# A change to a kernel

A Trainium2 kernel in raw Bass. Each change is traced through the code before it is run; then its result is given, and at the end why.

## The inputs

From the reference program:

~~~python
kernel_name = 'mk_flamingo_gated_d1_seqx_r4_e6a9f2'
~~~

The reference program's inputs, by name, type and shape:

~~~text
x: float32 [4, 512, 256]
ctx_1024: float32 [4, 1024, 256]
g_xattn: float32 [1]
g_ffn: float32 [1]
L0_xattn_cos: float32 [1024, 32]
L0_xattn_sin: float32 [1024, 32]
L0_xattn_ln_lat_g: float32 [256]
L0_xattn_ln_lat_b: float32 [256]
L0_xattn_ln_ctx_g: float32 [256]
L0_xattn_ln_ctx_b: float32 [256]
L0_xattn_Wq: float32 [256, 1024]
L0_xattn_Wkv: float32 [256, 2048]
L0_xattn_Wo: float32 [1024, 256]
L0_xattn_bo: float32 [256]
L0_ffn_w1: float32 [4, 256, 1024]
L0_ffn_b1: float32 [4, 1024]
L0_ffn_w2: float32 [4, 1024, 256]
L0_ffn_b2: float32 [4, 256]
L0_ffn_wr: float32 [256, 4]
L0_ffn_br: float32 [4]
~~~

## The kernel

This version passes the check below. Parts that the changes do not touch are left out, as marked.

~~~python
from contextlib import ExitStack
import concourse.bass as bass
from concourse import mybir
ALU = mybir.AluOpType
ACT = mybir.ActivationFunctionType
F32 = mybir.dt.float32
F32R = mybir.dt.float32r
EPS = 1e-5
CLIP = 11.0
EXP_LOW, EXP_HIGH = 1.6701700790245659e-05, 59874.14171519782
def flamingo_kernel(nc, x, ctx_in, g_xattn, g_ffn, cos, sin, lat_g, lat_b, ctx_g, ctx_b, w_q, w_kv, w_o, b_o,
                    w_1, b_1, w_2, b_2, w_r, b_r, out):
    P = 128
    B, N, D = x.shape
    S = ctx_in.shape[1]
    INNER = w_q.shape[1]
    HALF = cos.shape[1]
    DH = 2 * HALF
    E, _, HID = w_1.shape
    KT = D // P
    UNITS = INNER // (4 * DH)
    UW = 4 * DH
    ST = S // P
    NT = N // P
    CH = 4
    STEPS = 2 * CH
    BS = UNITS * STEPS
    PAIRS = 2 * UNITS
    MT = HID // P
    EARLY = (B - 1) * NT
    TS = 256
    SLOT_TILES = (2 * EARLY * P) // TS + E - 1
    JOBS = SLOT_TILES + E
    assert (P, KT, ST, NT, STEPS, DH, N) == (128, 2, 8, 4, ST, 64, 512)
    with ExitStack() as stack:
        def sb(name, shape, dt=F32):
            return stack.enter_context(nc.sbuf_tensor(name, [P] + shape, dt))
        def ps(name, width):
            return stack.enter_context(nc.psum_tensor(name, [P, width], F32))
        def sem(name):
            return stack.enter_context(nc.semaphore(name))
# ... lines 42 to 61 left out
        acc = sb("acc", [2, 2 * N])
        xacc = sb("xacc", [B * NT, D])
        k_raw = sb("k_raw", [UW])
        rot_c = sb("rot_c", [UW])
# ... lines 66 to 144 left out
        xs_d = nc.dram_tensor("slots_x", [SLOT_TILES * TS, D], F32)
        ys_d = nc.dram_tensor("slots_y", [SLOT_TILES * TS, D], F32)
# ... lines 147 to 170 left out
        l_st = sem("l_st")
# ... lines 172 to 206 left out
        wo_mm = sem("wo_mm")
        wo_out = sem("wo_out")
# ... lines 209 to 264 left out
        def step_no(b, u, s):
            return b * BS + (u * STEPS + s)
        def tile_no(b, t):
            return b * ST + t
        def kv_no(b, u, t):
            return b * BS + (u * ST + t)
        def pair_no(b, p):
            return b * PAIRS + p
        QH = N // 2
        TURN = BS - ST - 6
        NORM, SCALE, LOAD = TURN - 1, TURN - 2, TURN - 4
        L_TURN = TURN + ST
        L_AGG, L_NORM = SCALE - NT - 1, SCALE
        def wait(eng, semaphore, count):
            if not (isinstance(count, int) and count <= 0):
                eng.wait_ge(semaphore, count)
        def k_part(u, t, part):
            return kst[:, u % 2, :, part, t * P:(t + 1) * P]
        HALVES = 2 * B
        EH = EARLY // 2
        R_NORM, R_TURN = STEPS + 1, STEPS + 2
        R_RANK = R_TURN + EH + 1
        LATE_TILE = 4
        PIECE = 2
        PIECES = 4
        def piece_raw(piece):
            return wraw[:, (piece % 2) * 1024:(piece % 2 + 1) * 1024]
        def piece_of(piece, part):
            at = (piece // 2) * 4096 + part * 2048 + (piece % 2) * 1024
            return big[0][:, at:at + 1024]
        def x_row(j):
            return (rows, more)[j // 4 % 2][:, j % 4, :]
        def y_row(n):
            if n < 8:
                return x_row(n)
            if n < 16:
                return acc[:, (n - 8) // 4, (n - 8) % 4 * D:((n - 8) % 4 + 1) * D]
            if n < 20:
                return lat_r[:, n - 16, :]
            return (w_raw[:, n - 20, :] if n < 22 else l_aff[:, n - 22, :])
        def raw_of(job, half):
            store = wraw if job % 2 else pall
            return store[:, half * 2048:(half + 1) * 2048]
        def w_of(job, half, part):
            at = half * 4096 + part * 2048
            return big[job % 2][:, at:at + 2048]
        def attention(eng, before, step):
            before()
            for s in range(STEPS):
                step(0, 0, s, False)
            with eng.Fori(0, B - 1) as b:
                for u in range(1, UNITS + 1):
                    for s in range(STEPS):
                        step(b + u // UNITS, u % UNITS, s, False)
            for u in range(1, UNITS):
                for s in range(STEPS):
                    step(B - 1, u, s, True)
        SLOTS = ST + 3
        def is_first(b, u):
            return isinstance(b, int) and b == 0 and u == 0
        def next_unit(b, u):
            return (b, u + 1) if u + 1 < UNITS else (b + 1, 0)
        def next_pair(b, p):
            return (b, p + 1) if p + 1 < PAIRS else (b + 1, 0)
        block = stack.enter_context(nc.Block())
        @block.sync
        def _(sp):
            def bcast(v):
                return v.rearrange("(a n) -> a n", a=1).to_broadcast([P, v.shape[0]])
            def load_ctx(b, t):
                wait(sp, c_tr, tile_no(b, t) - 3)
                src = ctx_in[b] if isinstance(b, int) else ctx_in[bass.ds(b, 1)].rearrange("a s d -> (a s) d")
                sp.dma_start(rows[:, t % 4, :], src[t * P:(t + 1) * P, :]).then_inc(ld_ctx[t % 4], 16)
            def load_wq(b, u):
                if isinstance(b, int) and b * UNITS + u == 1:
                    sp.wait_ge(wq_ready, 1)
                wait(sp, wo_ready, b * UNITS + u - 1)
                sp.dma_start(w_raw[:], w_q[:, u * UW:(u + 1) * UW].rearrange("(k p) n -> p k n", p=P)).then_inc(ld_wq, 16)
            def load_wo(b, u, last):
                if last and u == UNITS - 1:
                    sp.wait_ge(wo_ready, b * UNITS + u)
                else:
# ... lines 347 to 352 left out
            def load_wkv(u):
                for k in range(KT):
                    sp.dma_start(wkv_raw[:, u, k], w_kv[k * P:(k + 1) * P, :].rearrange("p (w n) -> p w n", w=2)
                                 [:, :, u * UW:(u + 1) * UW]).then_inc(ld_w[u], 16)
            def before():
                load_ctx(0, 0)
                load_ctx(0, 1)
                load_wkv(0)
                load_ctx(0, 2)
                sp.dma_start(cosb[:], cos.rearrange("(t p) c -> p t c", p=P)).then_inc(ld_rope, 16)
                sp.dma_start(sinb[:, :, 1, :], sin.rearrange("(t p) c -> p t c", p=P)).then_inc(ld_rope, 16)
                load_ctx(0, 3)
                sp.dma_start(xacc[:, 0:NT, :], x[0].rearrange("(a p) d -> p a d", p=P)).then_inc(ld_x[0], 16)
                load_wq(0, 0)
                for u in range(1, UNITS):
                    load_wkv(u)
                    load_ctx(0, 3 + u)
                for t in range(3 + UNITS, ST):
                    load_ctx(0, t)
                sp.dma_start(gates2[:, 0:1], bcast(g_xattn)).then_inc(ld_small, 16)
                sp.dma_start(gates2[:, 1:2], bcast(g_ffn)).then_inc(ld_small, 16)
                sp.dma_start(bo_b[:], bcast(b_o)).then_inc(ld_bo, 16)
                sp.dma_start(brb[:], bcast(b_r)).then_inc(ld_small, 16)
                with nc.allow_non_contiguous_dma(reason="small vectors of the experts"):
                    sp.dma_start(b1t[:], b_1.rearrange("e (m p) -> p (e m)", p=P)).then_inc(ld_small, 16)
                    sp.dma_start(wrt[:], w_r.rearrange("(k p) e -> p k e", p=P)).then_inc(ld_small, 16)
                for t in range(1, B):
                    sp.dma_start(xacc[:, t * NT:(t + 1) * NT, :], x[t].rearrange("(a p) d -> p a d", p=P)).then_inc(ld_x[1], 16)
            def step(b, u, s, last):
                if s == 0:
                    nb, nu = next_unit(b, u)
                    if not (last and u == UNITS - 1):
                        load_wq(nb, nu)
                if s == 4:
                    load_wo(b, u, last)
                i = u * STEPS + s
                if not last and 0 <= i - LOAD < ST:
                    load_ctx(b + 1, i - LOAD)
                if last and i == STEPS:
                    sp.wait_ge(zeroed, 1)
                    sp.dma_start(xs_d[:].rearrange("(t p) d -> p t d", p=P),
                                 zeros.unsqueeze(1).to_broadcast([P, SLOT_TILES * TS // P, D])).then_inc(slots_clear, 16)
                if last and u == UNITS - 1:
                    if s == 1:
                        sp.wait_ge(r_owned, 1)
                        expert[0] = sp.value_load(owner[0:1, 0:1], min_val=0, max_val=E - 1)
                    for piece, at in enumerate((1, 1, 4, 5)):
                        if s == at:
                            load_piece(piece, expert[0])
                    if s == 5:
                        load_slots(0)
                        load_slots(1)
            expert = [None]
            def load_piece(piece, e):
                sp.wait_ge(pv_done, (B - 1) * BS + BS - STEPS)
                wait(sp, p_ready, piece - 1)
                k = (1, 4)[piece // 2]
                src = (w_1, w_2)[piece // 2][bass.ds(e, 1)].rearrange("b (a k p) n -> a p (b k) n", a=2, p=P)
                sp.dma_start(piece_raw(piece).rearrange("p (k n) -> p k n", k=k), src[piece % 2]).then_inc(ld_p[piece % 2], 16)
            def load_slots(k):
                for i in range(3):
                    sp.wait_ge(scattered[i], 16 * 8)
                wait(sp, s_tr, k - 1)
                sp.dma_start(x_slots[:, k % 2], xs_d[k * TS:(k + 1) * TS, :].rearrange("(i p) d -> p i d", p=P)
                             ).then_inc(ld_slot[k % 2], 16)
            def load_weights(job):
                if job < SLOT_TILES:
                    e = sp.value_load(owner[0:1, job:job + 1], min_val=0, max_val=E - 1)
                    views = (w_1[bass.ds(e, 1)].rearrange("b (k p) n -> p (b k) n", p=P),
                             w_2[bass.ds(e, 1)].rearrange("b (m p) n -> p (b m) n", p=P))
                else:
                    e = job - SLOT_TILES
                    views = (w_1[e].rearrange("(k p) n -> p k n", p=P), w_2[e].rearrange("(m p) n -> p m n", p=P))
                for half in range(2):
                    if job == 1 and half == 0:
                        sp.wait_ge(p_ready, PIECES)
                    elif job < 3:
                        sp.wait_ge(den_ready if job == 2 else pv_done, B * (PAIRS if job == 2 else BS))
                    else:
                        sp.wait_ge(w_ready[half], job - 2)
                    sp.dma_start(raw_of(job, half).rearrange("p (k n) -> p k n", k=views[half].shape[1]),
                                 views[half]).then_inc(f_ldw[job % 2][half], 16)
            def store_slots(k):
                sp.wait_ge(y_copied, k + 1)
                sp.dma_start(ys_d[k * TS:(k + 1) * TS, :].rearrange("(i p) d -> p i d", p=P),
                             y_st[:, k % 2, :].rearrange("p (i d) -> p i d", i=2)).then_inc(y_stored[k % 2], 16)
            attention(sp, before, step)
            load_weights(1)
            load_weights(2)
            sp.wait_ge(den_ready, B * PAIRS)
            sp.dma_start(b2b, b_2.rearrange("(a e) n -> a e n", a=1).to_broadcast([P, E, D])).then_inc(ld_b2, 16)
            for k in range(SLOT_TILES):
                if k:
                    store_slots(k - 1)
                    load_weights(k + 2)
                if k + 2 < SLOT_TILES:
                    load_slots(k + 2)
            store_slots(SLOT_TILES - 1)
            load_weights(JOBS - 2)
            load_weights(JOBS - 1)
            for t in range(B - 1):
                sp.wait_ge(fin, t + 1)
                sp.dma_start(out[t].rearrange("(a p) d -> p a d", p=P), xacc[:, t * NT:(t + 1) * NT, :]).then_inc(stored, 16)
            for i in range(NT):
                sp.wait_ge(y_out, (E - 1) * NT + i + 1)
                sp.dma_start(out[B - 1][i * P:(i + 1) * P, :], xacc[:, EARLY + i, :]).then_inc(stored, 16)
            sp.wait_ge(stored, 16 * (B - 1 + NT))
        @block.gpsimd
        def _(pool):
            g = nc.gpsimd
            def ctx_scale(b, t):
                pool.wait_ge(c_ag, tile_no(b, t) + 1)
                g.tensor_tensor(c_rs[:, t % 4, 0:1], c_mv[:, t % 4, 1:2], eps[:, 0:1], ALU.add).then_inc(c_e1, 1)
                pool.wait_ge(c_e1, tile_no(b, t) + 1)
                g.tensor_tensor(c_rs[:, t % 4, 1:2], c_rs[:, t % 4, 0:1], mhalf[:, 0:1], ALU.pow).then_inc(c_rstd, 1)
            def lat_scale(b):
                pool.wait_ge(l_ag, b * NT + NT)
                v = l_mv[:, :, 1]
                e1, r, w, e2 = (l_rs[:, i, :] for i in range(4))
                n = [b * 6]
                def chain(ins):
                    n[0] = n[0] + 1
                    ins.then_inc(l_ch, 1)
                    pool.wait_ge(l_ch, n[0])
                chain(g.tensor_tensor(e1, v, eps[:, 0:NT], ALU.add))
                chain(g.tensor_tensor(r, e1, mhalf[:, 0:NT], ALU.pow))
# ... lines 479 to 483 left out
            def wq_low(b, u):
                pool.wait_ge(wq_high, b * UNITS + u + 1)
                g.tensor_tensor(wq[:, 1], w_raw[:], wq[:, 0].bitcast(F32), ALU.subtract).then_inc(wq_ready, 1)
            def wo_low(b, u):
                pool.wait_ge(wo_high, b * UNITS + u + 1)
                g.tensor_tensor(wo[:, 1], w_raw[:], wo[:, 0].bitcast(F32), ALU.subtract).then_inc(wo_ready, 1)
            def rotate(b, u, t):
                n = kv_no(b, u, t)
                kh = k_raw[:].rearrange("p (h a c) -> p h a c", h=4, a=2)
                pool.wait_ge(kraw_out, n + 1)
                g.tensor_tensor(rot_s[:].rearrange("p (h a c) -> p h a c", h=4, a=2), kh[:, :, ::-1, :],
                                sinb[:, t].unsqueeze(1).to_broadcast([P, 4, 2, HALF]), ALU.mult).then_inc(rot2, 1)
                pool.wait_ge(rot1, n + 1)
                pool.wait_ge(rot2, n + 1)
                g.tensor_tensor(k_rot[:], rot_c[:], rot_s[:], ALU.add).then_inc(rot, 1)
            def rows_scale(lo, hi):
                pool.wait_ge(f_kept, hi // NT)
                n = hi - lo
                g.tensor_tensor(f_rs[:, 0, lo:hi], f_mv[:, lo:hi, 1], eps[:, 0:1].to_broadcast([P, n]), ALU.add).then_inc(f_eps, 1)
                pool.wait_ge(f_eps, 1 if lo == 0 else 2)
                g.tensor_tensor(f_rs[:, 1, lo:hi], f_rs[:, 0, lo:hi], mhalf[:, 0:1].to_broadcast([P, n]),
                                ALU.pow).then_inc(f_rstd, 1)
            def piece_low(piece):
                pool.wait_ge(p_high, piece + 1)
                g.tensor_tensor(piece_of(piece, 1), piece_raw(piece), piece_of(piece, 0).bitcast(F32),
                                ALU.subtract).then_inc(p_ready, 1)
            def scatter(n):
                j, r = (n // 2 + 4) % EARLY, n % 2
                if n == 0:
                    pool.wait_ge(r_routed, 1)
                    pool.wait_ge(slots_clear, 16)
                    pool.wait_ge(f_norm, EARLY)
                if n == 16:
                    pool.wait_ge(f_again, 4)
                g.indirect_dma_start(xs_d[:], bass.IndirectOffsetOnAxis(ap=route[:, r, j:j + 1], axis=0),
                                     x_row(j) if n < 16 else more[:, j, :], None,
                                     bounds_check=SLOT_TILES * TS - 1, oob_is_err=False).then_inc(scattered[n // 8], 16)
            def gather(n):
                if n == 0:
                    pool.wait_ge(y_stored[0], 16 * ((SLOT_TILES + 1) // 2))
                    pool.wait_ge(y_stored[1], 16 * (SLOT_TILES // 2))
                    pool.wait_ge(h_mm, SLOT_TILES * MT)
                j, r = n // 2, n % 2
                g.indirect_dma_start(y_row(n), None, ys_d[:],
                                     bass.IndirectOffsetOnAxis(ap=route[:, r, j:j + 1], axis=0),
                                     bounds_check=SLOT_TILES * TS - 1, oob_is_err=False).then_inc(gathered[n // 6], 16)
            def w_low(job, chunk):
                half, c = chunk // 4, chunk % 4
                cols = slice(c * 512, (c + 1) * 512)
                pool.wait_ge(w_high[half], (job - 1) * 4 + c + 1)
                low = g.tensor_tensor(w_of(job, half, 1)[:, cols], raw_of(job, half)[:, cols],
                                      w_of(job, half, 0)[:, cols].bitcast(F32), ALU.subtract)
                if c == 3:
                    low.then_inc(w_ready[half], 1)
            def before():
                g.memset(ident[:], 0.0).then_inc(const, 1)
                g.memset(mhalf[:], -0.5).then_inc(const, 1)
                g.memset(eps[:], EPS).then_inc(const, 1)
                g.memset(ones[:], 1.0).then_inc(const, 1)
                pool.wait_ge(const, 4)
                g.affine_select(out=ident[:], in_=ident[:], compare_op=ALU.not_equal, fill=1.0, base=0,
                                pattern=[[-1, P]], channel_multiplier=1).then_inc(const, 1)
                g.affine_select(out=tri[:], in_=ones[:], compare_op=ALU.is_gt, fill=0.0, base=0,
                                pattern=[[1, P]], channel_multiplier=-1).then_inc(const2, 1)
                g.iota(index[:], pattern=[[1, 16]], base=0, channel_multiplier=0,
                       allow_small_or_imprecise_dtypes=True).then_inc(const2, 1)
                g.iota(spans[:], pattern=[[TS, 6]], base=0, channel_multiplier=0,
                       allow_small_or_imprecise_dtypes=True).then_inc(const2, 1)
                for t in range(SLOTS):
                    if t < ST:
                        ctx_scale(0, t)
                    if t == 3:
                        pool.wait_ge(const, 6)
                    if 0 <= t - 3 < ST:
                        rotate(0, 0, t - 3)
                    if t == 3:
                        lat_scale(0)
                    if t == 5:
                        wq_low(0, 0)
            def step(b, u, s, last):
                i = u * STEPS + s
                make = not (last and u == UNITS - 1)
                if last and R_RANK + 3 <= i < R_RANK + 7:
                    for n in range(2):
                        scatter((i - R_RANK - 3) * 2 + n)
                if make:
                    rotate(*next_unit(b, u), s)
                if s == 3 and make:
                    wq_low(*next_unit(b, u))
                if s == 7:
                    wo_low(b, u)
                if not last and 0 <= i - SCALE < ST:
                    ctx_scale(b + 1, i - SCALE)
                if not last and i == L_NORM - 1:
                    lat_scale(b + 1)
                if last and i == STEPS:
                    pool.wait_ge(c_ready, B * ST)
                    g.memset(zeros, 0.0).then_inc(zeroed, 1)
                    rows_scale(0, EARLY)
                if last and R_RANK + 7 <= i < R_RANK + 10:
                    lo, hi = ((8, 14), (14, 20), (20, 24))[i - R_RANK - 7]
                    for n in range(lo, hi):
                        scatter(n)
                if last and u == UNITS - 1 and PIECE <= s < PIECE + PIECES:
                    piece_low(s - PIECE)
            attention(pool, before, step)
            for job in range(1, JOBS):
                for chunk in range(2 * 4):
                    w_low(job, chunk)
                    if job == 3 and chunk == 0:
                        rows_scale(EARLY, B * NT)
                    if SLOT_TILES < job and chunk == 3:
                        for n in range(8):
                            gather((job - SLOT_TILES - 1) * 8 + n)
        @block.scalar
        def _(act):
            a = nc.scalar
            def bcast(v):
                return v.rearrange("(a n) -> a n", a=1).to_broadcast([P, v.shape[0]])
            def k_split(b, u, t):
                act.wait_ge(k_tr, kv_no(b, u, t) + 1)
                a.activation(k_part(u, t, 0), tr[:, 0:UW].rearrange("p (j s) -> p j s", j=2), ACT.Copy).then_inc(k_out, 1)
            def kv_evac(b, u, t):
                act.wait_ge(kv_ready, kv_no(b, u, t) + 1)
                wait(act, rot, kv_no(b, u, t))
                a.activation(k_raw[:], kv[:, 0:UW], ACT.Copy).then_inc(kraw_out, 1)
                a.activation(val[:, u % 2, t, :], kv[:, UW:2 * UW], ACT.Copy).then_inc(kv_out, 1)
            def ctx_affine(b, t, bank, high=True):
                act.wait_ge(c_tr, tile_no(b, t) + 1)
                wait(act, c_ready, tile_no(b, t))
                for dst in ((ctx_t[:, 0, :, t * P:(t + 1) * P], c_aff) if high else (c_aff,)):
                    for k in range(KT):
                        last = a.activation(dst[:, k, :], bank[:, k * P:(k + 1) * P], ACT.Identity,
                                            scale=affine[:, 2, k:k + 1], bias=affine[:, 3, k:k + 1])
                last.then_inc(c_affd, 1)
            def lat_affine(b, hf, bank):
                act.wait_ge(l_tr, b * 2 + hf + 1)
# ... lines 621 to 626 left out
            def o_round(b, p):
                act.wait_ge(o_norm, pair_no(b, p) + 1)
                a.activation(o_sp[:, 0, p % 2, :], recip[:], ACT.Copy).then_inc(o_high, 1)
# ... lines 630 to 635 left out
            def wq_round(b, u):
                act.wait_ge(ld_wq, (b * UNITS + u + 1) * 16)
                a.activation(wq[:, 0], w_raw[:], ACT.Copy).then_inc(wq_high, 1)
            def wo_round(b, u):
                act.wait_ge(ld_wo, (b * UNITS + u + 1) * 64)
                a.activation(wo[:, 0], w_raw[:], ACT.Copy).then_inc(wo_high, 1)
            def q_round(b, p):
                act.wait_ge(q_mm, pair_no(b, p) + 1)
                a.activation(q_sp[:, p % 2, 0, :], mi[:], ACT.Copy).then_inc(q_high, 1)
# ... lines 645 to 658 left out
            def slots_round(k):
                act.wait_ge(s_tr, k + 1)
                a.activation(x_k[:, k % 2, 0], tr[:].rearrange("p (k n) -> p k n", k=KT), ACT.Copy).then_inc(s_high, 1)
# ... lines 662 to 669 left out
            def piece_round(piece):
                act.wait_ge(ld_p[piece % 2], 16 * (piece // 2 + 1))
                a.activation(piece_of(piece, 0), piece_raw(piece), ACT.Copy).then_inc(p_high, 1)
            def before():
                for i, v in enumerate((lat_g, lat_b, ctx_g, ctx_b)):
                    act.dma_start(affine_raw[i * KT:(i + 1) * KT, :], v.rearrange("(k p) -> k p", p=P)).then_inc(ld_aff, 16)
                wkv_round(0)
                act.wait_ge(aff_turned, 1)
                a.activation(affine[:].rearrange("p v k -> p (v k)"), mi[:, 0:4 * KT], ACT.Copy).then_inc(aff_ready, 1)
                act.wait_ge(aff_ready, 1)
                for t in range(SLOTS):
                    if 0 <= t - 3 < ST:
                        kv_evac(0, 0, t - 3)
                    if 0 <= t - 4 < ST - 1:
                        k_split(0, 0, t - 4)
                    if 0 <= t - 1 < ST:
                        ctx_affine(0, t - 1, sc[0][:, ((t - 1) % 2) * N:((t - 1) % 2 + 1) * N], high=False)
                    if t == 4:
                        wq_round(0, 0)
                    if t in (5, 6):
                        lat_affine(0, t - 5, sc[1][:, (t - 5) * N:(t - 4) * N])
                    if t == 7:
                        q_round(0, 0)
                    if t in (3, 5, 7):
                        wkv_round(t // 2)
            def step(b, u, s, last):
                i = u * STEPS + s
                p, c = u * 2 + s // CH, s % CH
                make = not (last and u == UNITS - 1)
                exps(b, u, s, 0)
                exps(b, u, s, 1)
                if make:
                    kv_evac(*next_unit(b, u), s)
                if s == 0:
                    k_split(b, u, ST - 1)
                elif make:
                    k_split(*next_unit(b, u), s - 1)
                if c == 1 and not (is_first(b, u) and s == 1):
                    o_round(*((b, p - 1) if p else (b - 1, PAIRS - 1)))
                if s == 3 and make:
                    wq_round(*next_unit(b, u))
                if s == 7:
                    wo_round(b, u)
                if is_first(b, u) and s == 4:
                    act.wait_ge(ld_small, 16 * 5)
                    a.activation(gates2[:, 2:4], gates2[:, 0:2], ACT.Tanh).then_inc(tanh_ready, 1)
                if not last and 0 <= i - TURN < ST:
                    ctx_affine(b + 1, i - TURN, tr)
                if not last and 0 <= i - L_TURN < 2:
                    lat_affine(b + 1, i - L_TURN, tr)
                if c == 1 and not (last and p == PAIRS - 1):
                    q_round(*next_pair(b, p))
                if last and R_TURN <= i < R_TURN + EH:
                    x_out(i - R_TURN)
                if last and i == R_RANK + 1:
                    act.wait_ge(f_diff, 1)
                    a.activation(f_tmp[:, 0:EARLY, :], f_logit[:, 0:EARLY, :], ACT.Exp).then_inc(f_exp, 1)
                if last and u == UNITS - 1 and PIECE <= s < PIECE + PIECES:
                    piece_round(s - PIECE)
                if last and i == BS - 1:
                    slots_round(0)
            attention(act, before, step)
            def gelu(n):
                job, m = n // MT, n % MT
                act.wait_ge(h_mm, n + 1)
                routed = job < SLOT_TILES
                h = hb[n % 4][:, 0:TS] if routed else hb[n % 4]
                at = n if routed else n - SLOT_TILES * MT
                bias = (b1k if routed else b1t)[:, at:at + 1]
                a.activation(h, h, ACT.Gelu, bias=bias).then_inc(h_act, 1)
            a.activation(gb[:], b1t[:], ACT.Gelu).then_inc(gb_done, 1)
            act.wait_ge(r_biased, 1)
            a.activation(gbk[:], b1k[:], ACT.Gelu).then_inc(gbk_done, 1)
            for n in range(JOBS * MT):
                job, m = n // MT, n % MT
                gelu(n)
                if job + 1 < JOBS:
                    w_round(job + 1, m)
                if n == 1:
                    o_round(B - 1, PAIRS - 1)
                if job + 1 < SLOT_TILES and m == 3:
                    slots_round(job + 1)
                if job in (LATE_TILE, LATE_TILE + 1) and m == 6:
                    x_out(EH + job - LATE_TILE)
                if job == LATE_TILE + 4 and m == 4:
                    act.wait_ge(f_diff, 2)
                    a.activation(f_tmp[:, EARLY:, :], f_logit[:, EARLY:, :], ACT.Exp).then_inc(f_exp, 1)
        @block.vector
        def _(dve):
            v = nc.vector
            def ctx_stats(b, t):
                dve.wait_ge(ld_ctx[t % 4], b * (16 * ST // 4) + 16 * (t // 4 + 1))
                v.bn_stats(c_bn[:, t % 4, :], rows[:, t % 4, :]).then_inc(c_st, 1)
            def ctx_aggregate(b, t):
                v.bn_aggr(c_mv[:, t % 4, :], c_bn[:, t % 4, :]).then_inc(c_ag, 1)
            def ctx_norm(b, t):
                dve.wait_ge(c_rstd, tile_no(b, t) + 1)
                v.tensor_scalar(rows[:, t % 4, :], rows[:, t % 4, :], c_mv[:, t % 4, 0:1], c_rs[:, t % 4, 1:2],
                                ALU.subtract, ALU.mult).then_inc(c_norm, 1)
            def ctx_low(b, t):
                dve.wait_ge(c_affd, tile_no(b, t) + 1)
                v.tensor_tensor(ctx_t[:, 1, :, t * P:(t + 1) * P], c_aff[:], ctx_t[:, 0, :, t * P:(t + 1) * P].bitcast(F32),
                                ALU.subtract).then_inc(c_ready, 1)
            def ctx_split(t):
                dve.wait_ge(c_affd, t + 1)
                v.tensor_copy(ctx_t[:, 0, :, t * P:(t + 1) * P], c_aff[:]).then_inc(c_high, 1)
                dve.wait_ge(c_high, t + 1)
                v.tensor_tensor(ctx_t[:, 1, :, t * P:(t + 1) * P], c_aff[:], ctx_t[:, 0, :, t * P:(t + 1) * P].bitcast(F32),
                                ALU.subtract).then_inc(c_ready, 1)
            def k_low(b, u, t):
                dve.wait_ge(k_out, kv_no(b, u, t) + 1)
                v.tensor_tensor(k_part(u, t, 1), tr[:, 0:UW].rearrange("p (j s) -> p j s", j=2),
                                k_part(u, t, 0).bitcast(F32), ALU.subtract).then_inc(k_ready, 1)
            def lat_stats(b, t):
                first = isinstance(b, int) and b == 0
                dve.wait_ge(ld_x[0 if first else 1], 16 if first else 16 * (B - 1))
                row = xacc[:, t, :] if isinstance(b, int) else xacc[:, bass.ds(b * NT + t, 1), :].rearrange("p a d -> p (a d)")
                v.bn_stats(l_bn[:, t, :], row).then_inc(l_st, 1)
            def lat_aggregate(b, t):
                v.bn_aggr(l_mv[:, t, :], l_bn[:, t, :]).then_inc(l_ag, 1)
            def lat_norm(b, t):
                dve.wait_ge(l_scale, b + 1)
                row = xacc[:, t, :] if isinstance(b, int) else xacc[:, bass.ds(b * NT + t, 1), :].rearrange("p a d -> p (a d)")
                v.tensor_scalar(lat_r[:, t, :], row, l_mv[:, t, 0:1], l_rs[:, 0, t:t + 1],
                                ALU.subtract, ALU.mult).then_inc(l_norm, 1)
            def lat_low(b, hf):
                dve.wait_ge(l_affd, b * 2 + hf + 1)
                sl = slice(hf * QH, (hf + 1) * QH)
                v.tensor_tensor(lat_t[:, 1, :, sl], l_aff[:], lat_t[:, 0, :, sl].bitcast(F32),
                                ALU.subtract).then_inc(l_ready, 1)
            def wkv_low(u):
                dve.wait_ge(wkv_h, u + 1)
                for w in range(2):
                    cols = slice(w * INNER + u * UW, w * INNER + (u + 1) * UW)
                    last = v.tensor_tensor(wkv[:, 1, :, cols], wkv_raw[:, u, :, w, :], wkv[:, 0, :, cols].bitcast(F32),
                                           ALU.subtract)
                last.then_inc(wkv_ready, 1)
            def rot_cos(b, u, t):
                wait(dve, k_tr, kv_no(b, u, t))
                dve.wait_ge(kv_out, kv_no(b, u, t) + 1)
                v.tensor_tensor(rot_c[:].rearrange("p (h c) -> p h c", h=8), kv[:, 0:UW].rearrange("p (h c) -> p h c", h=8),
                                cosb[:, t].unsqueeze(1).to_broadcast([P, 8, HALF]),
                                ALU.mult).then_inc(rot1, 1)
            def q_low(b, p):
                dve.wait_ge(q_high, pair_no(b, p) + 1)
                v.tensor_tensor(q_sp[:, p % 2, 1, :], mi[:], q_sp[:, p % 2, 0, :].bitcast(F32), ALU.subtract).then_inc(q_ready, 1)
            def clamp(b, u, s, i):
                dve.wait_ge(exp_done[i], step_no(b, u, s) + 1)
                v.tensor_scalar(prob[:, s % 2, i, :], prob[:, s % 2, i, :], EXP_LOW, EXP_HIGH,
                                ALU.max, ALU.min).then_inc(clamped[i], 1)
            def sums(b, u, s, i):
                c, q = s % CH, pair_no(b, u * 2 + s // CH)
                if c == 0:
                    return
# ... lines 824 to 842 left out
            def normalise(b, p):
                dve.wait_ge(pv_done, (pair_no(b, p) + 1) * CH)
                dve.wait_ge(rec_done, pair_no(b, p) + 1)
                v.tensor_tensor(recip[:], pv[:], recip[:], ALU.mult).then_inc(o_norm, 1)
            def o_low(b, p):
                dve.wait_ge(o_high, pair_no(b, p) + 1)
                v.tensor_tensor(o_sp[:, 1, p % 2, :], recip[:], o_sp[:, 0, p % 2, :].bitcast(F32),
                                ALU.subtract).then_inc(o_ready, 1)
            def residual(b, u, hf):
                dve.wait_ge(wo_mm, (b * UNITS + u) * 2 + hf + 1)
                if isinstance(b, int):
                    dst = xacc[:, b * NT + 2 * hf:b * NT + 2 * hf + 2, :]
                else:
                    dst = xacc[:, bass.ds(b * NT + 2 * hf, 2), :]
                v.scalar_tensor_tensor(dst, mi[:].rearrange("p (a d) -> p a d", a=2), tgate, dst,
                                       ALU.mult, ALU.add).then_inc(wo_out, 1)
            def before():
                for t in range(SLOTS):
                    if t < ST:
                        ctx_stats(0, t)
                        dve.wait_ge(c_st, t + 1)
                        ctx_aggregate(0, t)
                    if 0 <= t - 1 < ST:
                        ctx_norm(0, t - 1)
                    if t == 2:
                        wkv_low(0)
                    if 0 <= t - 2 < ST:
                        ctx_split(t - 2)
                    if t == 2:
                        dve.wait_ge(ld_rope, 16 * 2)
                        v.tensor_scalar(sinb[:, :, 0, :], sinb[:, :, 1, :], -1.0, None, ALU.mult).then_inc(const, 1)
                        dve.wait_ge(const, 6)
                        for i in range(NT):
                            lat_stats(0, i)
                            dve.wait_ge(l_st, i + 1)
                            lat_aggregate(0, i)
                    if 0 <= t - 3 < ST:
                        rot_cos(0, 0, t - 3)
                    if 0 <= t - 4 < ST - 1:
                        k_low(0, 0, t - 4)
                    if t == 4:
                        for i in range(NT):
                            lat_norm(0, i)
                    if t in (6, 7):
                        lat_low(0, t - 6)
                    if t == 8:
                        q_low(0, 0)
                    if t in (4, 6, 8):
                        wkv_low((t - 2) // 2)
            def step(b, u, s, last):
                i = u * STEPS + s
                p = u * 2 + s // CH
# ... lines 895 to 980 left out
            def row_at(tile, j):
                return tile[:, j, :] if isinstance(j, int) else tile[:, bass.ds(j, 1), :].rearrange("p a d -> p (a d)")
            def rows_bias(j, first):
                if first == 0:
                    dve.wait_ge(ld_bo, 16)
                row = row_at(xacc, j)
                v.scalar_tensor_tensor(row, bo_b[:], tgate, row, ALU.mult, ALU.add).then_inc(f_bias, 1)
            def rows_stats(j, t):
                v.bn_stats(f_bn[:, t, :], row_at(xacc, j)).then_inc(f_stat, 1)
            def rows_aggregate(t):
                v.bn_aggr(f_mv4[:, t, :], f_bn[:, t, :]).then_inc(f_agg, 1)
            def rows_keep(b):
                dve.wait_ge(f_agg, b * NT + NT)
                dst = f_mv[:, b * NT:(b + 1) * NT, :] if isinstance(b, int) else f_mv[:, bass.ds(b * NT, NT), :]
                v.tensor_copy(dst, f_mv4).then_inc(f_kept, 1)
            def rows_norm(hf):
# ... lines 997 to 1001 left out
                for i in range(2):
# ... lines 1003 to 1005 left out
                    dst = x_row(j) if hf < EH else f_rows[:, j % 4, :]
                    v.tensor_scalar(dst, xacc[:, j, :], f_mv[:, j, 0:1], f_rs[:, 1, j:j + 1],
                                    ALU.subtract, ALU.mult).then_inc(f_norm, 1)
            def rows_again():
                dve.wait_ge(scattered[0], 16 * 8)
                for j in range(4):
                    v.tensor_scalar(more[:, j, :], xacc[:, j, :], f_mv[:, j, 0:1], f_rs[:, 1, j:j + 1],
                                    ALU.subtract, ALU.mult).then_inc(f_again, 1)
            def logits(hf, src):
                dve.wait_ge(f_lmm, hf + 1)
                v.tensor_tensor(f_logit[:, 2 * hf:2 * hf + 2, :], src.rearrange("p (t e) -> p t e", e=E),
                                brb[:].unsqueeze(1).to_broadcast([P, 2, E]), ALU.add).then_inc(f_lout, 1)
            n_chain = [0]
            def chain(ins):
                n_chain[0] += 1
                ins.then_inc(f_chain, 1)
                dve.wait_ge(f_chain, n_chain[0])
            def rank_gates(lo, hi, part=None):
                R = hi - lo
# ... lines 1025 to 1043 left out
            def last_gates(lo, hi, part=None):
                R = hi - lo
# ... lines 1046 to 1065 left out
                    chain(v.tensor_tensor(r_base[:, e:e + 1], r_base[:, e - 1:e], r_tiles[:, e - 1:e], ALU.add))
                v.scalar_tensor_tensor(r_pos, r_base.unsqueeze(1).to_broadcast([P, EARLY, E]), float(TS), before_me,
                                       ALU.mult, ALU.add).then_inc(r_read, 1)
            def route_done():
                dve.wait_ge(r_read, 1)
                rank, gate = f_rank[:, 0:EARLY, :], f_gate[:, 0:EARLY, :]
                v.scalar_tensor_tensor(r_sel[:, 0], rank, 0.0, r_pos, ALU.is_equal, ALU.mult)
                chain(v.scalar_tensor_tensor(r_sel[:, 1], rank, 1.0, r_pos, ALU.is_equal, ALU.mult))
                chain(v.tensor_reduce(r_slot, r_sel, mybir.AxisListType.X, ALU.add))
                v.tensor_copy(route[:], r_slot).then_inc(r_routed, 1)
                v.scalar_tensor_tensor(r_sel[:, 0], rank, 0.0, gate, ALU.is_equal, ALU.mult)
                chain(v.scalar_tensor_tensor(r_sel[:, 1], rank, 1.0, gate, ALU.is_equal, ALU.mult))
                chain(v.tensor_reduce(gate2[:], r_sel, mybir.AxisListType.X, ALU.add))
            def route_owners():
                chain(v.tensor_tensor(r_after, index[:, 0:SLOT_TILES].unsqueeze(2).to_broadcast([P, SLOT_TILES, E - 1]),
                                      r_base[:, 1:E].unsqueeze(1).to_broadcast([P, SLOT_TILES, E - 1]), ALU.is_ge))
                chain(v.tensor_reduce(r_owner, r_after, mybir.AxisListType.X, ALU.add))
                v.tensor_copy(owner[:, 0:SLOT_TILES], r_owner).then_inc(r_owned, 1)
            def route_biases():
                b1e = b1t[:].rearrange("p (e m) -> p e m", e=E)
                for e in range(E):
                    ins = v.scalar_tensor_tensor(r_bias[:, e], r_owner.unsqueeze(2).to_broadcast([P, SLOT_TILES, MT]), float(e),
                                                 b1e[:, e].unsqueeze(1).to_broadcast([P, SLOT_TILES, MT]),
                                                 ALU.is_equal, ALU.mult)
                chain(ins)
                v.tensor_reduce(b1k[:].rearrange("p (k m) -> p k m", m=MT), r_bias.rearrange("p e k m -> p k m e"),
                                mybir.AxisListType.X, ALU.add).then_inc(r_biased, 1)
            def slots_low(k):
                dve.wait_ge(s_high, k + 1)
                v.tensor_tensor(x_k[:, k % 2, 1], tr[:].rearrange("p (k n) -> p k n", k=KT), x_k[:, k % 2, 0].bitcast(F32),
                                ALU.subtract).then_inc(s_ready, 1)
            attention(dve, before, step)
            def x_low(hf):
                dve.wait_ge(f_raw, hf + 1)
                sl = slice((hf - EH) * QH, (hf - EH + 1) * QH)
                v.tensor_tensor(x_t[:, 1, :, sl], tr[:].rearrange("p (k n) -> p k n", k=KT), x_t[:, 0, :, sl].bitcast(F32),
                                ALU.subtract).then_inc(f_xready, 1)
            def b2_sum(e):
                if e == 0:
                    dve.wait_ge(ld_b2, 16)
                    dve.wait_ge(o_ready, B * PAIRS)
                    chain(v.tensor_tensor(csum, b2b[:, 0, :], b2b[:, 1, :], ALU.add))
                else:
                    chain(v.tensor_tensor(csum, csum, b2b[:, e, :], ALU.add))
            def gelu_b1():
                dve.wait_ge(gb_done, 1)
                v.tensor_copy(gb_sp[:, 0, :], gb[:]).then_inc(gbh, 1)
                dve.wait_ge(gbh, 1)
                v.tensor_tensor(gb_sp[:, 1, :], gb[:], gb_sp[:, 0, :].bitcast(F32), ALU.subtract).then_inc(gb_ready, 1)
            def biases(e):
                dve.wait_ge(cs_mm, e + 1)
                ins = v.tensor_tensor(csum, yb[(e + 1) % 2][0][:, 0:D], csum, ALU.add)
                ins.then_inc(cs_out, 1)
                dve.wait_ge(cs_out, e + 1)
                if e == E - 1:
                    chain(v.tensor_scalar(csum, csum, fgate, None, ALU.mult))
            def hidden(n):
                dve.wait_ge(h_act, n + 1)
                wait(dve, y_mm, n - 3)
                routed = n // MT < SLOT_TILES
                w = TS if routed else N
                at = n if routed else n - SLOT_TILES * MT
                c = (gbk if routed else gb)[:, at:at + 1]
# ... lines 1129 to 1137 left out
            def combine(e):
# ... lines 1139 to 1141 left out
                for i in range(NT):
                    row, gate = xacc[:, EARLY + i, :], f_gate[:, EARLY + i, e:e + 1]
                    v.scalar_tensor_tensor(row, yb[e % 2][i // 2][:, (i % 2) * D:(i % 2 + 1) * D], gate, row,
                                           ALU.mult, ALU.add).then_inc(y_out, 1)
            def collect(j):
                if j % 3 == 0:
                    dve.wait_ge(gathered[j // 3], 16 * 6)
                for r in range(2):
                    row = xacc[:, j, :]
                    v.scalar_tensor_tensor(row, y_row(2 * j + r), gate2[:, r, j:j + 1], row, ALU.mult, ALU.add).then_inc(y_took, 1)
                    dve.wait_ge(y_took, 2 * j + r + 1)
            def finish(t):
                if t == B - 1:
                    dve.wait_ge(y_out, (E - 1) * NT)
                dst = xacc[:, t * NT:(t + 1) * NT, :]
                v.tensor_tensor(dst, dst, csum.unsqueeze(1).to_broadcast([P, NT, D]), ALU.add).then_inc(fin, 1)
            COLLECT = [4, 6, 7] + [MT + m for m in (0, 1, 3, 4, 6, 7)] + [2 * MT + m for m in (0, 1, 2)]
# ... lines 1159 to 1208 left out
        def _(pe):
# ... lines 1210 to 1260 left out
            def values(b, u, s):
                c, j, p = s % CH, s // CH, u * 2 + s // CH
                if c == 0:
                    wait(pe, o_norm, pair_no(b, p))
                for i in range(2):
                    pe.wait_ge(clamped[i], step_no(b, u, s) + 1)
                    for g in range(4):
                        half, h = g // 2, g % 2
                        at = (2 * j + h) * DH + half * 32
                        last = mm(pv[g * 32:(g + 1) * 32, :], val[:, u % 2, 2 * c + i, at:at + 32],
                                  prob[:, s % 2, i, h * N:(h + 1) * N], start=c == 0 and i == 0, stop=c == CH - 1 and i == 1)
                last.then_inc(pv_done, 1)
# ... lines 1273 to 1298 left out
            def slots_turn(k):
                pe.wait_ge(ld_slot[k % 2], 16 * (k // 2 + 1))
                for i in range(2):
                    for c in range(KT):
                        last = nc.tensor.transpose(tr[:, c * QH + i * P:c * QH + (i + 1) * P],
                                                   x_slots[:, k % 2, i, c * P:(c + 1) * P], ident[:])
                last.then_inc(s_tr, 1)
# ... lines 1306 to 1315 left out
            def router(hf, bank, at):
# ... lines 1317 to 1321 left out
                last.then_inc(f_lmm, 1)
            def before():
                pe.wait_ge(const, 5)
                pe.wait_ge(ld_aff, 16 * 4)
                nc.tensor.transpose(mi[:, 0:4 * KT], affine_raw, ident[0:4 * KT, 0:4 * KT]).then_inc(aff_turned, 1)
                for t in range(SLOTS):
                    if 0 <= t - 3 < ST:
                        pe.wait_ge(wkv_ready, 1)
                        kv_make(0, 0, t - 3)
                    if 0 <= t - 4 < ST - 1:
                        k_turn(0, 0, t - 4)
                    if 0 <= t - 1 < ST:
                        wait(pe, c_affd, t - 2)
                        ctx_turn(0, t - 1, sc[0][:, ((t - 1) % 2) * N:((t - 1) % 2 + 1) * N])
                    if t in (5, 6):
                        lat_turn(0, t - 5, sc[1][:, (t - 5) * N:(t - 4) * N])
                    if t == 7:
                        q_make(0, 0)
                pe.wait_ge(wkv_ready, UNITS)
            def step(b, u, s, last):
                i = u * STEPS + s
                p, c = u * 2 + s // CH, s % CH
                make = not (last and u == UNITS - 1)
                nb, nu = next_unit(b, u)
                score(b, u, s, 0)
                score(b, u, s, 1)
                turned = not last and 0 <= i - TURN - 1 < ST + 2 or last and R_TURN < i <= R_TURN + EH
                if make and turned:
                    kv_make(nb, nu, s)
                if last and i == R_RANK:
                    pe.wait_ge(f_lout, EH)
                if last and i == R_RANK + 3:
                    pe.wait_ge(r_read, 1)
                if s == 0 or make:
                    if last and turned:
                        router(i - R_TURN - 1, tr, UW // E)
                    elif turned and i - TURN - 1 < ST:
                        pe.wait_ge(c_affd, tile_no(b + 1, i - TURN - 1) + 1)
                    elif turned:
                        pe.wait_ge(l_affd, 2 * (b + 1) + i - L_TURN)
                    k_turn(*((nb, nu, s - 1) if s else (b, u, ST - 1)))
                if make and not turned:
                    kv_make(nb, nu, s)
                if c == 0 and not (is_first(b, u) and s == 0):
                    pe.wait_ge(q_ready, pair_no(b, p) + 1)
                    wait(pe, wo_out, (b * UNITS + u) * 2 - (2 if s == 0 else 0))
                    denominators(*((b, p - 1) if p else (b - 1, PAIRS - 1)))
                if s in (2, 3) and not is_first(b, u):
                    pe.wait_ge(q_ready, pair_no(b, p + 1) + 1)
                    wait(pe, wo_out, (b * UNITS + u) * 2 + s - 4)
                    project(*((b, u - 1) if u else (b - 1, UNITS - 1)), s - 2)
                if c == 1 and not (last and p == PAIRS - 1):
                    wait(pe, den_turned, pair_no(b, p))
                    q_make(*next_pair(b, p))
                if not (is_first(b, u) and s == 0):
                    values(*((b, u, s - 1) if s else (b, u - 1, STEPS - 1) if u else (b - 1, UNITS - 1, STEPS - 1)))
                if not last and TURN <= i < L_TURN + 2:
                    pe.wait_ge(k_ready, kv_no(nb, nu, s - 1) + 1 if s else kv_no(b, u, ST - 1) + 1)
                    if i < L_TURN:
                        ctx_turn(b + 1, i - TURN, tr)
                    else:
                        lat_turn(b + 1, i - L_TURN, tr)
                if last and R_TURN <= i < R_TURN + EH:
                    pe.wait_ge(k_ready, kv_no(nb, nu, s - 1) + 1 if s else kv_no(b, u, ST - 1) + 1)
                    wait(pe, f_lout, i - R_TURN)
                    x_turn(i - R_TURN)
                if last and i == R_RANK + 1:
                    pe.wait_ge(k_ready, kv_no(nb, nu, s - 1) + 1)
                    count_slots()
                if last and i == BS - 1:
                    pe.wait_ge(k_ready, B * BS)
                    slots_turn(0)
            attention(pe, before, step)
            values(B - 1, UNITS - 1, STEPS - 1)
            w1v = [big[i][:, 0:4096].rearrange("p (l k n) -> p l k n", l=2, k=KT) for i in range(2)]
            w2v = [big[i][:, 4096:8192].rearrange("p (l m n) -> p l m n", l=2, m=MT) for i in range(2)]
            def hidden(n):
                job, m = n // MT, n % MT
                routed = job < SLOT_TILES
                if m == 0:
                    if routed:
                        pe.wait_ge(s_ready, job + 1)
                    elif job == SLOT_TILES:
                        pe.wait_ge(f_xready, 2)
                    if job:
                        pe.wait_ge(w_ready[0], job)
                if n == 3:
                    pe.wait_ge(o_norm, B * PAIRS)
                for k in range(KT):
                    last = three(hb[n % 4][:, 0:TS] if routed else hb[n % 4],
                                 lambda l: w1v[job % 2][:, l, k, m * P:(m + 1) * P],
                                 lambda l: x_k[:, job % 2, l, k, :] if routed else x_t[:, l, k, :], k == 0, k == KT - 1)
                last.then_inc(h_mm, 1)
            def outputs(n):
                job, m = n // MT, n % MT
                e = job - SLOT_TILES
                pe.wait_ge(h_ready, n + 1)
                if m == 0:
                    if job:
                        pe.wait_ge(w_ready[1], job)
                    if e < 0:
                        wait(pe, y_copied, job - 1)
                    elif e == 0:
                        pe.wait_ge(f_lout, HALVES)
# ... lines 1426 to 1477 left out
INPUTS = ["x", "ctx_1024", "g_xattn", "g_ffn", "L0_xattn_cos", "L0_xattn_sin", "L0_xattn_ln_lat_g", "L0_xattn_ln_lat_b",
          "L0_xattn_ln_ctx_g", "L0_xattn_ln_ctx_b", "L0_xattn_Wq", "L0_xattn_Wkv", "L0_xattn_Wo", "L0_xattn_bo",
          "L0_ffn_w1", "L0_ffn_b1", "L0_ffn_w2", "L0_ffn_b2", "L0_ffn_wr", "L0_ffn_br"]
def kernel(**inputs):
    import numpy as np
    import concourse.bacc as bacc
    from concourse.bass_utils import run_bass_kernel_spmd
    nc = bacc.Bacc("TRN2", target_bir_lowering=False, num_devices=1)
    arrays, args = {}, []
    for name in INPUTS:
        value = np.ascontiguousarray(inputs[name])
        arrays[f"in_{name}"] = value
        args.append(nc.dram_tensor(f"in_{name}", value.shape, mybir.dt.from_np(value.dtype), kind="ExternalInput").ap())
    shape = inputs["x"].shape
    args.append(nc.dram_tensor("out", shape, F32, kind="ExternalOutput").ap())
# ... lines 1493 to 1495 left out
~~~

## The check

Each version is built for the chip and then run in the instruction-level simulator with its race detector on. The run must end, and the outputs must be finite and agree with the reference within bounds. A version can fail by a data race, a semaphore race, a deadlock, NaN or inf, wrong values, a read of memory that it has not written, or a refusal by the build. The simulator fills memory that was never written with NaN and refuses most reads of bytes that still belong to an earlier tile. The race detector takes semaphore waits and drains, with what follows from them, as order. Queue order serves between TensorE's matmuls and transposes, except in the row-tile case below; on another engine it does not order a compute instruction's write after an earlier compute instruction's read, whatever the distance. It also counts as data races, when nothing orders them, two engines on one PSUM bank and 32-partition quadrant, reads included; two matmuls from different row tiles of one tiling mode into one bank and quadrant; and two Pool instructions in which different Q7 cores both read or both write the same 16 partitions, the cores being counted from each operand's start partition. A wait on an engine's compute instruction covers its earlier compute instructions. Most reads of SBUF or PSUM bytes last written under another tensor's name are refused, padding included.

## Change 1, to the kernel above

~~~diff
--- before.py
+++ after.py
@@ -308,11 +308,11 @@
         def w_of(job, half, part):
             at = half * 4096 + part * 2048
             return big[job % 2][:, at:at + 2048]
-        def attention(eng, before, step):
+        def attention(before, step):
             before()
             for s in range(STEPS):
                 step(0, 0, s, False)
-            with eng.Fori(0, B - 1) as b:
+            for b in range(B - 1):
                 for u in range(1, UNITS + 1):
                     for s in range(STEPS):
                         step(b + u // UNITS, u % UNITS, s, False)
@@ -436,7 +436,7 @@
                 sp.wait_ge(y_copied, k + 1)
                 sp.dma_start(ys_d[k * TS:(k + 1) * TS, :].rearrange("(i p) d -> p i d", p=P),
                              y_st[:, k % 2, :].rearrange("p (i d) -> p i d", i=2)).then_inc(y_stored[k % 2], 16)
-            attention(sp, before, step)
+            attention(before, step)
             load_weights(1)
             load_weights(2)
             sp.wait_ge(den_ready, B * PAIRS)
@@ -586,7 +586,7 @@
                         scatter(n)
                 if last and u == UNITS - 1 and PIECE <= s < PIECE + PIECES:
                     piece_low(s - PIECE)
-            attention(pool, before, step)
+            attention(before, step)
             for job in range(1, JOBS):
                 for chunk in range(2 * 4):
                     w_low(job, chunk)
@@ -728,7 +728,7 @@
                     piece_round(s - PIECE)
                 if last and i == BS - 1:
                     slots_round(0)
-            attention(act, before, step)
+            attention(before, step)
             def gelu(n):
                 job, m = n // MT, n % MT
                 act.wait_ge(h_mm, n + 1)
@@ -1094,7 +1094,7 @@
                 dve.wait_ge(s_high, k + 1)
                 v.tensor_tensor(x_k[:, k % 2, 1], tr[:].rearrange("p (k n) -> p k n", k=KT), x_k[:, k % 2, 0].bitcast(F32),
                                 ALU.subtract).then_inc(s_ready, 1)
-            attention(dve, before, step)
+            attention(before, step)
             def x_low(hf):
                 dve.wait_ge(f_raw, hf + 1)
                 sl = slice((hf - EH) * QH, (hf - EH + 1) * QH)
@@ -1391,7 +1391,7 @@
                 if last and i == BS - 1:
                     pe.wait_ge(k_ready, B * BS)
                     slots_turn(0)
-            attention(pe, before, step)
+            attention(before, step)
             values(B - 1, UNITS - 1, STEPS - 1)
             w1v = [big[i][:, 0:4096].rearrange("p (l k n) -> p l k n", l=2, k=KT) for i in range(2)]
             w2v = [big[i][:, 4096:8192].rearrange("p (l m n) -> p l m n", l=2, m=MT) for i in range(2)]
~~~

### Trace

1. The hunks, in order.
- Hunk 1: `attention` loses `eng`, and `with eng.Fori(0, B - 1) as b:` becomes `for b in range(B - 1):`. The `b` given to every `step` becomes a Python int. No buffer, bank or semaphore is declared or removed.
- Hunks 2 to 6: the five calls (`sp`, `pool`, `act`, `dve`, `pe`) drop the first argument.
All helpers that take `b` are touched through its type, among them the indices into `xacc`, `ctx_in` and every wait count.

2. Sizes. `scatter` runs for n = 0..23 with `j, r = (n // 2 + 4) % EARLY, n % 2`, so EARLY is 12. With NT = 4, `EARLY = (B - 1) * NT` gives B = 4. `wkv_round(t // 2)` for t in (3, 5, 7) covers units 1, 2, 3, so UNITS = 4. Then BS = 32, PAIRS = 8, TURN = 18, SCALE = 16, LOAD = 14, L_TURN = 26, L_AGG = 11 and L_NORM = 16.

3. Call sites. All five calls pass `(before, step)`, matching the new signature. Each `before` and `step` is defined in the engine's own function, and `eng` is used nowhere else in `attention`. No leftover call is printed.

4. Trips of the unrolled loop. The prelude gives step(0, 0, s). Trip b = 0 gives units (0,1), (0,2), (0,3), (1,0). Trip b = 1 gives (1,1), (1,2), (1,3), (2,0). Trip b = 2 ends at (3,0). The tail gives (3,1) to (3,3) with `last` True. This is the sequence of the hardware loop, so increments come in the same order on each queue.

5. Do the wait counts change? `step_no`, `tile_no`, `kv_no` and `pair_no` are arithmetic in `b`. For step (1,0,0), `step_no` is 32; for (3,0,0) it is 96. The former register expressions had the same values. `wait` skips a count only when it is an int at or below zero. In the loop the smallest candidates, such as `wo_ready` with `b * UNITS + u - 1` for load_wq(0, 2), give 1, which is still waited for. A skipped wait for zero or less would hold back nothing anyway. Counts close.

6. Next: every place that tests the type of `b`.
- `is_first`: `isinstance(b, int) and b == 0 and u == 0`. Among loop steps the pairs with u = 0 are (1,0), (2,0) and (3,0), and b is not 0, so the result is still False.
- `load_wq`: the extra wait needs `b * UNITS + u == 1`. The prelude's call for (0,1) takes it, as before. The loop's first call is for (0,2), index 2, so no trip takes it.
- `load_ctx`: `ctx_in[b] if isinstance(b, int)` gives batch b, shape [S, D], the rows the rearranged slice gave.

7. `residual` has both forms: `dst = xacc[:, b * NT + 2 * hf:b * NT + 2 * hf + 2, :]` for an int. For b = 2, hf = 1 that is rows 10 and 11, equal to `bass.ds(b * NT + 2 * hf, 2)`. `rows_keep` likewise uses `b * NT:(b + 1) * NT`. `row_at` indexes by `j` itself. These three close.

8. `lat_stats`. The flag `first = isinstance(b, int) and b == 0` is False for batches 1 to 3, so `dve.wait_ge(ld_x[0 if first else 1], ... 16 * (B - 1))` still waits for 48. The load wait is right. The next line is different: `row = xacc[:, t, :] if isinstance(b, int) else xacc[:, bass.ds(b * NT + t, 1), :]...`. The int form has no `b * NT`. It was correct when the only int was 0, in the `before` call.

9. Does an int above 0 reach it? The DVE `step` body is left out. The printed partners fix the batch: Pool calls `lat_scale(b + 1)` at i = L_NORM - 1, ACT `lat_affine(b + 1, i - L_TURN, tr)`, and PE `lat_turn(b + 1, ...)`. `lat_scale(1)` waits for `l_ag` at 1 * 4 + 4 = 8, so statistics of later latents must be made on DVE. `lat_aggregate` is the printed function that increments `l_ag`, and its input `l_bn` comes from `lat_stats`. For trips 0, 1, 2 these are batches 1, 2, 3, all now ints.

10. Addresses by hand. Batch 1, t = 0: before the change row 4, now row 0. Batch 2, t = 3: before row 11, now row 3. Batch 3, t = 0: before row 12, now row 0. `sp.dma_start(xacc[:, t * NT:(t + 1) * NT, :], x[t]...)` puts x[1] in rows 4..7, so batch 1's latents are no longer what is read.

11. `lat_norm` has the same conditional: `row = xacc[:, t, :] if isinstance(b, int)`. It writes `lat_r[:, t, :]` from batch 0's rows. `lat_r` feeds the latent turn, then `lat_t` and the queries. Batches 1, 2 and 3 therefore get queries from batch 0's residual stream, as updated so far by `residual(0, ...)`, while `residual(b, ...)` adds the attention output to the proper rows 4..15. The rows exist and were written, so nothing is read unwritten or out of bounds.

12. Is the result finite and visibly different? Normalisation of finite rows stays finite, and `clamp` bounds the probabilities. The queries belong to another sample, so the attention output of three batches out of four differs, scaled by `tgate`. It also moves the norm and the router's choice of experts. The printed input lines do not show the gate values; only a gate near zero would hide it.

13. Can the misplaced reads also race? `residual(0, u, hf)` writes rows 0..3 in units 1 to 3 of trip 0, on the same engine that now reads them for batch 1. The Trainium skill warns that the Vector engine's drain does not make a same-engine read after write safe. Partial order exists: `dve.wait_ge(l_scale, b + 1)` in `lat_norm` follows Pool's wait on `l_ag`, covering DVE work before the last aggregate. PE's project follows `pe.wait_ge(q_ready, ...)`, so `residual`, through `wo_mm`, covers DVE work before that `q_low`. Whether a `lat_stats` or `lat_norm` shares a step with a `residual` of those rows is decided in the left-out DVE step. A race is possible and not shown.

14. Remaining effects. Unrolling lengthens the instruction streams; no printed line limits that. SP's `value_load` is in the `last` part and is unchanged. Nothing printed suggests a hang or a build refusal.

15. Weighing. The wrong row index in `lat_stats` and `lat_norm` occurs on every schedule for batches 1 to 3. A data race on `xacc` rows 0..3 is the serious rival, and would be met sooner if the unseen step places the accesses together. Resting on the printed lines, the forecast is finite but wrong values.

Verdict before the run: it gives wrong values (chance of passing: 3 in 100).

### Result

The version failed with a data race.

~~~text
RaceCondition: Single-core race (core 0)
READ(xacc) without proper synchronization with prior op WRITE(xacc) which is DVE instruction #162, but this READ is only synchronized with DVE instructions through #158.
Prior Instruction I-4910 : DVE TensorScalarPtr wait:S[wo_mm]>=1 out=[dt.float32@xacc_set:[[4096, 128], [1, 512]]] in=[dt.float32@mi_set:[[512, 128], [1, 512]], dt.float32@gates2_set+2:[[4, 128], [1, 1]], dt.float32@xacc_set:[[4096, 128], [1, 512]]] op0=AluOpType.mult reverse0=False op1=AluOpType.add reverse1=False apply_transpose=False is_tensor_scalar_addr=False is_scalar_tensor_tensor=True is_tensor_tensor_scan=False negate_second_output=False  update:S[wo_out]++1
Current Instruction I-4915 : DVE BNStats wait:S[ld_x1]>=48 out=[dt.float32@l_bn_set:[[24, 128], [1, 6]]] in=[dt.float32@xacc_set:[[4096, 128], [1, 256]]]  update:S[l_st]++1
~~~

## Trying a fix

Steps 8 and 10 found the missing `b * NT`, and step 11 its twin in `lat_norm`; step 13 foresaw the race. I-4915, waiting for `ld_x1` at 48, reads row 0, inside the 512 elements that I-4910, `residual(0, 0, 0)`, writes. Both int rows need the offset.

~~~diff
--- before.py
+++ after.py
@@ -784,5 +784,5 @@
                 first = isinstance(b, int) and b == 0
                 dve.wait_ge(ld_x[0 if first else 1], 16 if first else 16 * (B - 1))
-                row = xacc[:, t, :] if isinstance(b, int) else xacc[:, bass.ds(b * NT + t, 1), :].rearrange("p a d -> p (a d)")
+                row = xacc[:, b * NT + t, :]
                 v.bn_stats(l_bn[:, t, :], row).then_inc(l_st, 1)
             def lat_aggregate(b, t):
@@ -790,5 +790,5 @@
             def lat_norm(b, t):
                 dve.wait_ge(l_scale, b + 1)
-                row = xacc[:, t, :] if isinstance(b, int) else xacc[:, bass.ds(b * NT + t, 1), :].rearrange("p a d -> p (a d)")
+                row = xacc[:, b * NT + t, :]
                 v.tensor_scalar(lat_r[:, t, :], row, l_mv[:, t, 0:1], l_rs[:, 0, t:t + 1],
                                 ALU.subtract, ALU.mult).then_inc(l_norm, 1)
~~~

Batches 1 to 3 again read rows 4 to 15, which the loads counted by `ld_x[1]` filled and which `residual` of the earlier batch does not touch. Batch 0 keeps rows 0 to 3. No wait, increment or buffer changes. The remaining risk is a similar test of the type of `b` in a left-out line, or a limit on the longer unrolled streams; neither shows in the printed code, so a pass is likely. Chance of passing: 87 in 100.

The patched version passed the check.

The run confirms that adding `b * NT` in both helpers removes the reported race and lets the unrolled kernel pass; it was not run on a chip. Neither hunk was tested alone, so the need for the `lat_norm` one rests on the arithmetic. It is a cure: each read returns to its own batch's rows, no order is added, and the unrolling is kept. The dropped `bass.ds` forms had become dead code.

## Why change 1 failed

On the Vector engine, a read of bytes that an earlier instruction of the same queue wrote needs a wait or a drain that covers the write; the check does not take queue order there. In the kernel before the change, the register form kept `lat_stats` and `lat_norm` for batches 1 to 3 on rows 4 and up, disjoint from that residual's rows. The program would be wrong on a chip in any case, because the wrong rows give three batches wrong queries.

The trace in hindsight. Steps 8 to 11 found the cause and the rows correctly. Step 5 was wrong that the smallest counts in the loop are 1: `wait(pe, wo_out, (b * UNITS + u) * 2 + s - 4)` gives 0 at unit (0,1), s = 2, and is now skipped. This is harmless, as the step itself says of zero counts.

Step 13 left the race at "possible and not shown". Its units 1 to 3 leave out `residual(0, 3, hf)`, whose project PE makes in unit (1,0). It argued mainly from `l_scale`, which guards `lat_norm`, and from `q_ready`. Neither orders `lat_stats` after a fresh `residual`. The only wait that `lat_stats` holds is on `ld_x`, and `wo_out`, which `residual` increments, is waited for in the printed code only by PE.

The timing could be narrowed from printed lines. PE projects unit (0,0) at `s in (2, 3)` of unit 1, that is i = 10 and 11. `L_AGG` is 11, and Pool's `lat_scale(b + 1)` at i = 15 needs all four aggregates. The misplaced reads therefore likely fall close behind that residual, though the DVE lines that place both are left out.

Step 15 ranked wrong values first, because the wrong row index occurs on every schedule. A race is raised when the read is met, before any comparison of outputs, so the wrong values were never observed. The patched version shows neither failure.

Step 14 places SP's `value_load` in the `last` part only. `load_weights` holds another, which runs after `attention` and is equally unchanged.

To carry over. When a hardware loop becomes a Python loop, check every `isinstance(b, int)` branch for indices that were right only at 0. If a read moves onto rows that another instruction of the same Vector queue writes, look for a semaphore wait or a drain covering that write before forecasting wrong values.
